# A change to a kernel

A Trainium2 kernel in raw Bass. Each change is traced through the code before it is run; then its result is given, and at the end why.

## The inputs

From the reference program:

~~~python
kernel_name = 'mk_gnn_ffn_d1_gnn_r32_4f9da9'
~~~

The reference program's inputs, by name, type and shape:

~~~text
x: float32 [3125, 256]
src: int32 [53125]
dst: int32 [53125]
L0_gnn_W_self: float32 [256, 256]
L0_gnn_W_neigh: float32 [256, 256]
L0_gnn_b: float32 [256]
L0_ffn_gate_w: float32 [256, 16]
L0_ffn_gate_b: float32 [16]
L0_ffn_w1: float32 [16, 256, 512]
L0_ffn_b1: float32 [16, 512]
L0_ffn_w2: float32 [16, 512, 256]
L0_ffn_b2: float32 [16, 256]
L0_ffn_gamma: float32 [256]
L0_ffn_beta: float32 [256]
~~~

## The kernel

This version passes the check below. Parts that the changes do not touch are left out, as marked.

~~~python
import concourse.bass as bass
from concourse import mybir
from contextlib import ExitStack
N = 3125
D = 256
E = 53125
NEXP = 16
F = 512
EPS = 1e-5
P = 128
KC = D // P
FC = F // P
BT = 125
NB = N // BT
GB = 5
NG = NB // GB
GT = GB * BT
ET = -(-E // P)
TPR = 8
ER = ET // TPR
ETP = ET + 8
QT = 4
QR = 4
RING = QT * QR
NIT = ET // RING
LAG = 2
AGGW = N + P + 9
FAR = 1.0e6
NWIN = -(-N // P)
WSS = 16.0
WS1 = 16.0
WS2 = 64.0
NITEM = NEXP + (2 * N - NEXP) // P
SKIP = 1 << 20
ARENA = 7680
NTHR = -(-N // P)
def build(nc, x, src, dst, w_self, w_neigh, gnn_b, gate_w, gate_b, w1, b1, w2, b2, gamma, beta, out):
    f32, f16, i32, u32 = mybir.dt.float32, mybir.dt.float16, mybir.dt.int32, mybir.dt.uint32
    ALU = mybir.AluOpType
    ACT = mybir.ActivationFunctionType
    AX = mybir.AxisListType
    ctx = ExitStack()
    with ctx:
        def sb(name, shape, dt=f32):
            return ctx.enter_context(nc.sbuf_tensor(name, shape, dt))
        def sem(name):
            return ctx.enter_context(nc.semaphore(name))
        def dram(name, shape, dt=f32):
            return nc.dram_tensor(name, shape, dt, kind="Internal").ap()
# ... lines 50 to 55 left out
        AGG = sb("AGG", [P, KC + 1, AGGW])
# ... lines 57 to 84 left out
        def part(words):
            a = at[0]
            at[0] += words
            assert at[0] <= ARENA, at[0]
            return arena[:, a:a + words]
        pro = W2[:, :, :, :, :].rearrange("p e s c f -> p (e s c f)").bitcast(f32)
        X = pro[0:BT, 0:NB * D].rearrange("p (b d) -> p b d", d=D)
        H = pro[0:BT, NB * D:2 * NB * D].rearrange("p (b d) -> p b d", d=D)
        pr1 = W1[:, :, :, :, :].rearrange("p e s c f -> p (e s c f)").bitcast(f32)
        H16 = pr1[0:BT, 0:NB * D].bitcast(f16).rearrange("p (b a d) -> p b a d", a=2, d=D)
        o = NB * D
        L = TPR * P
        srow = pr1[0:ER, o:o + L].bitcast(i32)
        drow = pr1[0:ER, o + L:o + 2 * L].bitcast(i32)
        drow2 = pr1[0:ER, o + 2 * L:o + 3 * L].bitcast(i32)
        srowf = pr1[0:ER, o + 3 * L:o + 4 * L]
        drowf = pr1[0:ER, o + 4 * L:o + 5 * L]
        drowf2 = pr1[0:ER, o + 5 * L:o + 6 * L]
        o += 6 * L
        wsf = pr1[:, o:o + KC * D].rearrange("p (k d) -> p k d", d=D)
# ... lines 105 to 109 left out
        tmp0 = [pr1[0:BT, a:a + NB] for a in (o + 290, o + 320)]
        bmin = pr1[0:ER, o + 350:o + 351]
        bmax = pr1[0:ER, o + 351:o + 352]
        bad = pr1[0:ER, o + 352:o + 353]
        badf = pr1[0:1, o + 353:o + 354]
        lateness = pr1[0:1, o + 354:o + 355]
# ... lines 116 to 121 left out
        wstg2 = W2[:, NEXP - 1, :, :, :].rearrange("p s c f -> p (s c f)").bitcast(f32)
        srcT = part(ET)
        relT = part(ETP)
        base_row = part(ER).bitcast(i32)
        stage = part(RING).bitcast(i32).rearrange("p (h u) -> p h u", u=QT)
# ... lines 127 to 138 left out
        BK = NB * 2
        CH = BK // NG
# ... lines 141 to 145 left out
        AFTER_GT = N + 1
        ag = [AFTER_GT]
        def spare(words):
            a = ag[0]
            ag[0] += words
            assert ag[0] <= (KC + 1) * AGGW, ag[0]
            return agg_f[:, a:a + words]
# ... lines 153 to 183 left out
        WPLACE = 2 * KC * F + 4 * FC * D
# ... lines 185 to 188 left out
        part(4 * D + 4 + 4 * P + 2 * 4 + 2 * FC + 2 * F + 2 * F + 4 * D)
        XX3 = [part(GB * 2 * D)]
        a = AFTER_GT + WPLACE
        w1_f = W1[:, :, :, :, :].rearrange("p e s c f -> p (e s c f)").bitcast(f32)
        w2_f = W2[:, :, :, :, :].rearrange("p e s c f -> p (e s c f)").bitcast(f32)
        late = [f[:, s * GB * 2 * D:(s + 1) * GB * 2 * D] for f in (w1_f, w2_f) for s in range(6)]
        XX3 += late[0:NG - 1]
        XX3 = [z.rearrange("p (b a d) -> p b a d", a=2, d=D) for z in XX3]
        late = late[NG - 1:]
        Z = [z.rearrange("p (b k d) -> p b k d", k=2, d=D) for z in late[0:NG]]
        late = late[NG:]
        Y = [late[c // 2][:, c % 2 * GB * D:(c % 2 + 1) * GB * D].rearrange("p (b d) -> p b d", d=D) for c in range(NG)]
# ... lines 201 to 203 left out
        at[0] = 0
        stats3 = part(GB * 6).rearrange("p (b s) -> p b s", s=6)
        mv3 = [part(GB * 2)[0:BT, :].rearrange("p (b s) -> p b s", s=2) for _ in range(2)]
        rstd3 = [part(GB)[0:BT, :] for _ in range(2)]
        nmr3 = [part(GB)[0:BT, :] for _ in range(2)]
        tmp3 = [part(GB)[0:BT, :] for _ in range(2)]
        PS = ctx.enter_context(nc.psum_tensor("PS", [P, 8, 512], f32))
        p_agg = [PS[:, b * (KC + 1):(b + 1) * (KC + 1), 0:P] for b in range(2)]
# ... lines 212 to 225 left out
        consts_made = sem("consts_made")
        edges_loaded = sem("edges_loaded")
        edge_pads = sem("edge_pads")
        x_loaded = [sem(f"x_loaded{c}") for c in range(NG)]
        h_made = sem("h_made")
        h_hi = sem("h_hi")
        h_lo = sem("h_lo")
        h_lo_dve = sem("h_lo_dve")
# ... lines 234 to 242 left out
        waits_passed = sem("waits_passed")
        rows_ready = sem("rows_ready")
        edge_T = sem("edge_T")
        edge_out = sem("edge_out")
# ... lines 247 to 290 left out
        gT_copied = sem("gT_copied")
        tail_loaded = sem("tail_loaded")
        delta = sem("delta")
        expd = sem("expd")
        ohs_made = sem("ohs_made")
        pos_made = sem("pos_made")
        counted = sem("counted")
        item_cols = sem("item_cols")
        item_T = sem("item_T")
        items_ready = sem("items_ready")
        xs_in = [sem(f"xs_in{s}") for s in range(4)]
        x16_made = sem("x16_made")
        x16_copied = sem("x16_copied")
        meta_taken = sem("meta_taken")
        w1_copied = sem("w1_copied")
        w2_copied = sem("w2_copied")
        l1_done = sem("l1_done")
        relu_done = sem("relu_done")
        hi_split = sem("hi_split")
        h_split = sem("h_split")
        l2_done = sem("l2_done")
        yo_ready = sem("yo_ready")
        yo_out = [sem(f"yo_out{s}") for s in range(4)]
        zx_loaded = [sem(f"zx_loaded{q}") for q in range(NG)]
        z_added = sem("z_added")
        summed = sem("summed")
        scaled = sem("scaled")
        stats_made = sem("stats_made")
        normed = sem("normed")
        out_ready = sem("out_ready")
        out_stored = sem("out_stored")
        out_b = out.rearrange("(c b p) d -> c p b d", p=BT, b=GB)
        POOL_LOW = 3
        BANKED = [slice(b, min(b + 2, GB)) for b in range(0, GB, 2)]
        HT = TPR // 2
        x_b = x.rearrange("(c b p) d -> c p b d", p=BT, b=GB)
        h_b = h_tab.rearrange("(c b p) d -> c p b d", p=BT, b=GB)
        DMA = 16
        def carry(engine):
            engine.sem_inc(waits_passed, 1)
        def counted_link(engine, signal, base):
            n = [0]
            def link(ins, alone=False):
                n[0] += 1
                ins.then_inc(signal, 1)
                engine.wait_ge(signal, base + n[0])
                if alone:
                    carry(engine)
            return link, n
        def rsqrt(v, link, var, tmp, y):
            link(v.tensor_scalar(tmp[0], var, EPS, None, ALU.add))
            link(v.tensor_scalar(tmp[1].bitcast(i32), tmp[0].bitcast(i32), 1, None, ALU.logical_shift_right))
            link(v.tensor_scalar(y.bitcast(i32), tmp[1].bitcast(i32), -1.0, float(0x5F3759DF), ALU.mult, ALU.add))
            for _ in range(3):
                link(v.scalar_tensor_tensor(tmp[1], y, -0.5, y, ALU.mult, ALU.mult))
                link(v.tensor_tensor(tmp[1], tmp[1], tmp[0], ALU.mult))
                link(v.scalar_tensor_tensor(y, tmp[1], 1.5, y, ALU.add, ALU.mult))
        def run_item(job, n, ahead, m):
            k = n + ahead
            if m is not None:
                job(k % 4, m + k // 4)
            elif 0 <= k < NITEM:
                job(k % 4, k // 4)
        block = ctx.enter_context(nc.Block())
        SPANS = [(0, LAG, "both", None), (LAG, LAG + 1, "both", "first"), (LAG + 1, NEXP - 1, "both", "block"),
                 (NEXP - 1, NEXP, "last w1", "block"), (NEXP, NIT - 1, None, "block"), (NIT - 1, NIT, None, "last")]
        LATE = [(0, 1, None, False, False), (1, LAG + 1, "both", False, False), (LAG + 1, LAG + 2, "both", True, False),
                (LAG + 2, NEXP, "both", True, True), (NEXP, NEXP + 1, "last w1", True, True), (NEXP + 1, NIT, None, True, True)]
        @block.sync
        def _(sp):
            full = ER - 1
            rest = E - full * L
            sp.wait_ge(edge_pads, 3)
            for t, a in ((srow, src), (drow, dst), (drow2, dst)):
                sp.dma_start(t[0:full, :], a[0:full * L].rearrange("(r c) -> r c", c=L)).then_inc(edges_loaded, DMA)
                sp.dma_start(t[full:ER, 0:rest], a[full * L:E].rearrange("(r c) -> r c", r=1)).then_inc(edges_loaded, DMA)
            for c in range(NG):
                sp.dma_start(X[:, c * GB:(c + 1) * GB, :], x_b[c]).then_inc(x_loaded[c], DMA)
            for t, a in ((wsf, w_self.rearrange("(k p) d -> p k d", p=P)),
                         (wnf, w_neigh.rearrange("(k p) d -> p k d", p=P)),
# ... lines 371 to 376 left out
            for c in range(NG):
                if c < POOL_LOW:
                    sp.wait_ge(h_lo, c + 1)
                else:
                    sp.wait_ge(h_lo_dve, c - POOL_LOW + 1)
                sp.dma_start(h_b[c], H16[:, c * GB:(c + 1) * GB, :, :].rearrange("p b a d -> p b (a d)")).then_inc(h_stored, DMA)
            sp.wait_ge(h_stored, NG * DMA)
            sp.wait_ge(edge_out, 6)
# ... lines 385 to 390 left out
            def block_load(j):
                sp.wait_ge(hT_made, j + 1)
                sp.dma_start(hx_h[0:BT, :, :], h_tab[bass.ds(j * BT, BT), :].rearrange("p (a d) -> p a d", a=2)).then_inc(hxh_loaded, DMA)
                sp.wait_ge(x1_made, j + 1)
                sp.dma_start(hx_x[0:BT, :], x[bass.ds(j * BT, BT), :]).then_inc(hxx_loaded, DMA)
            def block_store(j):
                sp.wait_ge(x1_ready, j + 1)
                sp.dma_start(xx_tab[bass.ds(j * BT, BT), :].rearrange("p (a d) -> p a d", a=2), xx[0:BT, :, :]).then_inc(xx_stored, DMA)
                sp.wait_ge(xt_lo, j + 1)
                carry(sp)
                sp.dma_start(xh_tab[bass.ds(j * BT, BT), :].rearrange("p (a d) -> p a d", a=2), xh[0:BT, :, :]).then_inc(xh_stored, DMA)
# ... lines 402 to 414 left out
                    if own:
                        block_load(i - LAG)
                    if own in ("block", "last"):
                        block_store(i - LAG - 1)
            block_load(NB - 1)
            block_store(NB - 2)
            block_store(NB - 1)
            sp.wait_ge(logits_out, NB)
            sp.wait_ge(xx_stored, (NB + 1) * DMA)
            sp.wait_ge(xh_stored, (NB + 1) * DMA)
            sp.dma_start(wstg3.rearrange("p (c d) -> p c d", d=D),
                         w2[NEXP - 1, :, :].rearrange("(c p) d -> p c d", p=P)).then_inc(w2_loaded, DMA)
            def xx_load(q):
                sp.dma_start(XX3[q][0:BT, :, :, :],
                             xx_tab[q * GT:(q + 1) * GT, :].rearrange("(b p) (a d) -> p b a d", p=BT, a=2)).then_inc(zx_loaded[q], DMA)
            sp.wait_ge(w2_lo, NEXP + 1)
            sp.wait_ge(x16_made, 4)
            xx_load(0)
            sp.dma_start(b2s, b2).then_inc(tail_loaded, DMA)
            sp.dma_start(gamma_b, gamma.rearrange("(a d) -> a d", a=1).to_broadcast([BT, D])).then_inc(tail_loaded, DMA)
            sp.wait_ge(w2_copied, NITEM)
            xx_load(1)
            for s in range(4):
                sp.wait_ge(yo_out[s], NITEM // 4 * DMA)
            for q in range(NG):
                if q >= 2:
                    xx_load(q)
                sp.dma_start(Z[q][0:BT, :, :, :],
                             z_tab[2 * q * GT:2 * (q + 1) * GT, :].rearrange("(b p k) d -> p b k d", p=BT, k=2)).then_inc(zx_loaded[q], DMA)
            for q in range(NG):
                sp.wait_ge(out_ready, q + 1)
                sp.dma_start(out_b[q], Y[q][0:BT, :, :]).then_inc(out_stored, DMA)
            sp.wait_ge(out_stored, NG * DMA)
        @block.gpsimd
        def _(pool):
            g = nc.gpsimd
            g.iota(iota[:, :], [[1, P]], base=0, channel_multiplier=0, allow_small_or_imprecise_dtypes=True).then_inc(consts_made, 1)
            g.iota(iotap[:, :], [[0, 1]], base=0, channel_multiplier=1, allow_small_or_imprecise_dtypes=True).then_inc(consts_made, 1)
            g.iota(need[0:1, 1:ER + 1], [[BT, NIT], [0, 2]], base=-BT * (LAG - 1), channel_multiplier=0,
                   allow_small_or_imprecise_dtypes=True).then_inc(consts_made, 1)
            g.memset(ident[:, :], 0.0).then_inc(consts_made, 1)
            g.memset(lower[:, :], 0.0).then_inc(consts_made, 1)
            g.memset(bias_one[:, :], WSS).then_inc(consts_made, 1)
            g.memset(ones16[:, :], 1.0).then_inc(consts_made, 1)
            pool.wait_ge(consts_made, 3)
            g.memset(need[0:1, 0:1], 0.0).then_inc(consts_made, 1)
            pool.wait_ge(consts_made, 8)
            g.affine_select(out=ident[:, :], in_=ident[:, :], compare_op=ALU.not_equal, fill=1.0,
                            base=0, pattern=[[-1, P]], channel_multiplier=1).then_inc(consts_made, 1)
            g.affine_select(out=lower[:, :], in_=lower[:, :], compare_op=ALU.is_ge, fill=1.0,
                            base=0, pattern=[[-1, BT]], channel_multiplier=1).then_inc(consts_made, 1)
            g.tensor_copy(iota16[:, :], iota[:, :]).then_inc(consts_made, 1)
            pool.wait_ge(consts_made, 11)
            g.tensor_copy(ident16[:, :], ident[:, :]).then_inc(consts_made, 1)
            g.tensor_copy(lower16[:, :], lower[:, :]).then_inc(consts_made, 1)
            pool.wait_ge(edges_loaded, 6 * DMA)
            g.tensor_copy(srowf, srow).then_inc(rows_ready, 1)
            g.memset(AGG[:, :, :], 0.0).then_inc(consts_made, 1)
            for c in range(POOL_LOW):
                bs = slice(c * GB, (c + 1) * GB)
                pool.wait_ge(h_hi, c + 1)
                g.tensor_tensor(H16[:, bs, 1, :], H[:, bs, :], H16[:, bs, 0, :], ALU.subtract).then_inc(h_lo, 1)
            pool.wait_ge(h_stored, NG * DMA)
            pool.wait_ge(flag_ready, 1)
# ... lines 479 to 500 left out
            for c in range(NG):
                js = slice(c * CH, (c + 1) * CH)
                pool.wait_ge(eq_made, c + 1)
                if c >= 2:
# ... lines 505 to 507 left out
                if c == 0:
                    g.tensor_tensor(oh2, oh2, wt.unsqueeze(3).to_broadcast([BT, NB, 2, NEXP]), ALU.mult).then_inc(gate_step, 1)
                    pool.wait_ge(gate_step, 1)
                    g.tensor_tensor(gates, oh2[:, :, 0, :], oh2[:, :, 1, :], ALU.add).then_inc(gates_made, 1)
            def fetch(s, m):
                n = 4 * m + s
                pool.wait_ge(x16_copied, n + 1)
                carry(pool)
                g.tensor_copy(idx[:, s:s + 1], tok_of[:, bass.ds(n, 1)]).then_inc(idx_made, 1)
                pool.wait_ge(idx_made, n + 1)
                carry(pool)
                g.indirect_dma_start(xsr[:, s, :].bitcast(f16), None, xh_tab[:, :],
                                     bass.IndirectOffsetOnAxis(ap=idx[:, s:s + 1], axis=0)).then_inc(xs_in[s], DMA)
            def take(s, m):
                if not (isinstance(m, int) and m == 0):
                    pool.wait_ge(yo_out[s], DMA * m)
                carry(pool)
                g.tensor_copy(meta[:, s, :], meta_of[:, bass.ds(4 * m + s, 1), :].rearrange("p n w -> p (n w)")).then_inc(meta_taken, 1)
            def send(s, m):
                pool.wait_ge(yo_ready, 4 * m + s + 3)
                carry(pool)
                g.indirect_dma_start(z_tab[:, :], bass.IndirectOffsetOnAxis(ap=meta[:, s, 0:1].bitcast(i32), axis=0),
                                     yo[:, s, :], None, bounds_check=2 * N - 1, oob_is_err=False).then_inc(yo_out[s], DMA)
            def pool_step(n, m=None):
                for job, ahead in ((fetch, 6), (send, 0), (take, 2)):
                    run_item(job, n, ahead, m)
            pool.wait_ge(tok_of_made, 1)
            for n in range(-6, 4):
                if n == -2:
                    pool.wait_ge(meta_of_made, 2)
                pool_step(n)
            with pool.Fori(1, NITEM // 4 - 2) as m:
                for s in range(4):
                    pool_step(s, m)
            for n in range(NITEM - 8, NITEM):
                pool_step(n)
            def add_x1(q):
                pool.wait_ge(scaled, q + 1)
                g.tensor_tensor(Y[q][0:BT, :, :], Y[q][0:BT, :, :], XX3[q][0:BT, :, 0, :], ALU.add).then_inc(out_ready, 1)
            def add_z(q):
                pool.wait_ge(zx_loaded[q], 2 * DMA)
                for bs in BANKED:
                    g.tensor_tensor(Z[q][0:BT, bs, 0, :], Z[q][0:BT, bs, 0, :], Z[q][0:BT, bs, 1, :], ALU.add).then_inc(z_added, 1)
            for q in range(NG - 1):
                add_z(q)
            add_x1(0)
            add_z(NG - 1)
            for q in range(1, NG):
                add_x1(q)
        @block.scalar
        def _(act):
            a = nc.scalar
            act.wait_ge(edge_T, 1)
            a.activation(srcT[:, 0:ET].rearrange("p (r j) -> p j r", j=TPR), PS[:, 0:TPR, 0:ER], ACT.Copy).then_inc(edge_out, 1)
            a.activation(relT[:, 0:ET].rearrange("p (r j) -> p j r", j=TPR), PS[:, 0:TPR, P:P + ER], ACT.Copy).then_inc(edge_out, 1)
            a.activation(base_row[0:1, :], PS[0:1, 0, 2 * P:2 * P + ER], ACT.Copy).then_inc(edge_out, 1)
            a.activation(b1T[:, :], PS[:, 2, 2 * P:2 * P + NEXP * FC], ACT.Copy).then_inc(edge_out, 1)
            for c in range(NG):
                bs = slice(c * GB, (c + 1) * GB)
                act.wait_ge(h_made, c + 1)
                a.activation(H16[:, bs, 0, :], H[:, bs, :], ACT.Copy).then_inc(h_hi, 1)
            act.wait_ge(edge_out, 6)
            act.wait_ge(h_stored, NG * DMA)
            act.wait_ge(flag_ready, 1)
            flag = act.value_load(irregular[0:1, 0:1], min_val=0, max_val=1)
            with act.If(flag == 1):
                with act.Fori(0, NWIN) as w:
                    with act.Fori(0, ER) as r:
                        act.wait_ge(fb_done, ER * w + r + 1)
                        a.activation(stage[:, 0:2, :], srcT[:, bass.ds(TPR * r, TPR)].rearrange("p (h u) -> p h u", u=QT),
                                     ACT.Copy).then_inc(fb_staged, 1)
                act.wait_ge(fb_done, ER * NWIN + 1)
            def stage_quad(i, s):
                act.wait_ge(quads_done, QR * i + s + 1)
                a.activation(stage[:, s, :], srcT[:, bass.ds(RING * i + QT * s, QT)], ACT.Copy).then_inc(stage_ready, 1)
            def hT_out(j):
                act.wait_ge(hT_made, j + 2)
                a.activation(hT, p_hT[:, :, :, 0:BT], ACT.Copy).then_inc(hT_copied, 1)
            def xt_high(j):
                act.wait_ge(xt_made, j + 1)
                act.wait_ge(xh_stored, DMA * (j + 1))
                a.activation(xh[0:BT, 0, :], xx[0:BT, 1, :], ACT.Copy).then_inc(xt_hi, 1)
            def xtT_out(j):
                act.wait_ge(xtT_made, j + 1)
                a.activation(xtT, p_xT[:, :, 0:BT], ACT.Copy).then_inc(xtT_copied, 1)
            for lo, hi, weights, first, second in LATE:
                with act.Fori(lo, hi) as i:
                    stage_quad(i, 0)
                    if second:
                        xt_high(i - LAG - 2)
                    stage_quad(i, 1)
# ... lines 599 to 602 left out
                    if weights == "both":
                        act.wait_ge(w1_loaded, DMA * i)
                        a.activation(W1[:, bass.ds(i - 1, 1), 0, :, :].rearrange("p e k f -> p (e k f)"), wstg1, ACT.Copy, scale=WS1).then_inc(w1_hi, 1)
                    if weights == "last w1":
                        act.wait_ge(w1_loaded, DMA * NEXP)
                        act.wait_ge(w1_lo, NEXP)
                        a.activation(W1[:, NEXP - 1, 0, :, :].rearrange("p k f -> p (k f)"), wstg2, ACT.Copy, scale=WS1).then_inc(w1_hi, 1)
                    stage_quad(i, 2)
                    stage_quad(i, 3)
                    if weights == "both":
                        act.wait_ge(w2_loaded, DMA * i)
                        a.activation(W2[:, bass.ds(i - 1, 1), 0, :, :].rearrange("p e c d -> p (e c d)"), wstg2, ACT.Copy, scale=WS2).then_inc(w2_hi, 1)
            xt_high(NB - 3)
            hT_out(NB - 2)
# ... lines 617 to 625 left out
            act.wait_ge(w1_lo, NEXP + 1)
            a.activation(W2[:, NEXP - 1, 0, :, :].rearrange("p c d -> p (c d)"), wstg3, ACT.Copy, scale=WS2).then_inc(w2_hi, 1)
            act.wait_ge(gT_made, 1)
            a.activation(gT, p_gT[:, 0:NB, 0:BT], ACT.Copy).then_inc(gT_copied, 1)
            def x_out(s, m):
                n = 4 * m + s
                act.wait_ge(x16_made, n + 1)
                act.wait_ge(l1_done, n + 1)
                a.activation(xT[:, s % 2, :, :, :], p_x16[s % 2], ACT.Copy).then_inc(x16_copied, 1)
            def relu(s, m):
                n = 4 * m + s
                act.wait_ge(l1_done, n + 3)
                act.wait_ge(w1_copied, n + 1)
                act.wait_ge(h_split, n + 1)
                for c in range(FC):
                    ins = a.activation(hr[:, s % 2, c * P:(c + 1) * P], p_h[s % 2][:, c * P:(c + 1) * P], ACT.Relu,
                                       bias=b1e[:, s % 2, c:c + 1], scale=1.0 / WS1)
                ins.then_inc(relu_done, 1)
            def high(s, m):
                n = 4 * m + s
                act.wait_ge(relu_done, n + 3)
                act.wait_ge(l2_done, n + 1)
                a.activation(hh[:, s % 2, :], hr[:, s % 2, :], ACT.Copy).then_inc(hi_split, 1)
            def weigh(s, m):
                n = 4 * m + s
                act.wait_ge(l2_done, n + 3)
                act.wait_ge(meta_taken, n + 1)
                if not (isinstance(m, int) and m == 0):
                    act.wait_ge(yo_out[s], DMA * m)
                a.activation(yo[:, s, :], p_y[s % 2], ACT.Copy, scale=meta[:, s, 1:2]).then_inc(yo_ready, 1)
            act.wait_ge(items_ready, 1)
            act.sem_inc(relu_done, 2)
            act.sem_inc(yo_ready, 2)
            act.sem_inc(x16_copied, 4)
            def act_step(n, m=None):
                for job, ahead in ((x_out, 3), (relu, 2), (high, 2), (weigh, 0)):
                    run_item(job, n, ahead, m)
# ... lines 663 to 669 left out
            for q in range(NG):
                act.wait_ge(stats_made, q + 1)
                for b in range(GB):
                    ins = a.activation(Y[q][0:BT, b, :], p_sum[q % 2][:, b, :], ACT.Identity,
                                       bias=nmr3[q % 2][:, b:b + 1], scale=rstd3[q % 2][:, b:b + 1])
                ins.then_inc(normed, 1)
        @block.tensor
        def _(pe):
            t = nc.tensor
            pe.wait_ge(consts_made, 14)
            pe.wait_ge(rows_ready, 3)
            for j in range(TPR):
                t.transpose(PS[:, j, 0:ER], srowf[:, j * P:(j + 1) * P], ident[0:ER, 0:ER])
                t.transpose(PS[:, j, P:P + ER], drowf[:, j * P:(j + 1) * P], ident[0:ER, 0:ER])
            t.transpose(PS[0:1, 0, 2 * P:2 * P + ER], bmin, ident[0:ER, 0:ER])
            t.transpose(PS[0:1, 1, 2 * P:2 * P + ER], bad, ident[0:ER, 0:ER])
            pe.wait_ge(const_loaded, 7 * DMA)
            ins = t.transpose(PS[:, 2, 2 * P:2 * P + NEXP * FC], b1rows, ident[0:NEXP * FC, 0:NEXP * FC])
# ... lines 688 to 690 left out
            def tile_sums(bank, s, u, h, first, last):
                p = p_agg[bank]
                for k in range(KC):
                    for a in range(2):
                        t.matmul(p[:, k, :], msg[:, s, u, a, k * P:(k + 1) * P], oh[:, h, u, :],
                                 start=(first and a == 0), stop=(last and a == 1))
                return t.matmul(p[:, KC, :], ones16[:, :], oh[:, h, u, :], start=first, stop=last)
# ... lines 698 to 708 left out
            def turn_h(j):
                pe.wait_ge(hxh_loaded, DMA * (j + 1))
                for a in range(2):
                    for k in range(KC):
                        ins = t.transpose(p_hT[:, a, k, 0:BT], hx_h[0:BT, a, k * P:(k + 1) * P], ident16[0:BT, 0:BT])
                ins.then_inc(hT_made, 1)
            def x1_sum(j):
                pe.wait_ge(hT_copied, j + 1)
                pe.wait_ge(x1_made, j + 1)
                t.matmul(p_x1, bias_one[:, :], brow[:, :], start=True, stop=False)
                for ha, wa in ((0, 0), (1, 0), (0, 1)):
                    for k in range(KC):
                        t.matmul(p_x1, hT[:, ha, k, :], ws[:, wa, k, :], start=False, stop=False)
                pe.wait_ge(mean_made, j + 1)
                for k in range(KC):
                    ins = t.matmul(p_x1, meanT[:, k, :], wn[:, k, :], start=False, stop=(k == KC - 1))
                ins.then_inc(x1_summed, 1)
            def turn_xt(j):
                pe.wait_ge(xt_made, j + 1)
                for k in range(KC):
                    ins = t.transpose(p_xT[:, k, 0:BT], xx[0:BT, 1, k * P:(k + 1) * P], ident[0:BT, 0:BT])
                ins.then_inc(xtT_made, 1)
            def gate(j):
                pe.wait_ge(xtT_copied, j + 1)
                for k in range(KC):
                    ins = t.matmul(p_lg, xtT[:, k, :], gw[:, k, :], start=(k == 0), stop=(k == KC - 1))
                ins.then_inc(logits, 1)
# ... lines 736 to 778 left out
            def turn(s, m):
                n = 4 * m + s
                pe.wait_ge(xs_in[s], DMA * (m + 1))
                pe.wait_ge(x16_copied, n + 3)
                v = xsr[:, s, :].bitcast(f16).rearrange("p (a k h) -> p a k h", a=2, k=KC)
                for h in range(2):
                    for k in range(KC):
                        ins = t.transpose(p_x16[s % 2][:, h, k, :], v[:, h, k, :], ident16[:, :])
                ins.then_inc(x16_made, 1)
            def up(s, m):
                n = 4 * m + s
                pe.wait_ge(w1_copied, n + 1)
                pe.wait_ge(x16_copied, n + 5)
                pe.wait_ge(relu_done, n + 1)
                for c in range(FC):
                    terms = [(wa, xa, k) for wa, xa in ((0, 0), (0, 1), (1, 0)) for k in range(KC)]
                    for y, (wa, xa, k) in enumerate(terms):
                        ins = t.matmul(p_h[s % 2][:, c * P:(c + 1) * P], w1e[:, s % 2, wa, k, c * P:(c + 1) * P],
                                       xT[:, s % 2, xa, k, :], start=(y == 0), stop=(y == len(terms) - 1))
                ins.then_inc(l1_done, 1)
            def down(s, m):
                n = 4 * m + s
                pe.wait_ge(w2_copied, n + 1)
                pe.wait_ge(h_split, n + 3)
                pe.wait_ge(yo_ready, n + 1)
                terms = [(h, wa, c) for h, wa in ((hh, 0), (hh, 1), (hl, 0)) for c in range(FC)]
                for y, (h, wa, c) in enumerate(terms):
                    ins = t.matmul(p_y[s % 2], h[:, s % 2, c * P:(c + 1) * P], w2e[:, s, wa, c, :],
                                   start=(y == 0), stop=(y == len(terms) - 1))
                ins.then_inc(l2_done, 1)
# ... lines 809 to 813 left out
            def pe_step(n, m=None):
                for job, ahead in ((turn, 3), (up, 2), (down, 0)):
                    run_item(job, n, ahead, m)
            for n in range(-3, 4):
                pe_step(n)
            with pe.Fori(1, NITEM // 4 - 1) as m:
                for s in range(4):
                    pe_step(s, m)
            for n in range(NITEM - 4, NITEM):
                pe_step(n)
            pe.wait_ge(tail_loaded, 2 * DMA)
            pe.wait_ge(yo_ready, NITEM + 2)
            for q in range(NG):
                s = q % 2
                pe.wait_ge(zx_loaded[q], 2 * DMA)
                if q >= 2:
                    pe.wait_ge(normed, q - 1)
                for b in range(GB):
                    pe.wait_ge(z_added, len(BANKED) * q + b // 2 + 1)
                    t.matmul(p_sum[s][:, b, :], ident[0:BT, 0:BT], XX3[q][0:BT, b, 1, :], start=True, stop=False)
                    t.matmul(p_sum[s][:, b, :], ident[0:BT, 0:BT], Z[q][0:BT, b, 0, :], start=False, stop=False)
                    ins = t.matmul(p_sum[s][:, b, :], gT[:, GB * q + b, :], b2s, start=False, stop=True)
                    if b % 2 == 1 or b == GB - 1:
                        ins.then_inc(summed, 1)
        @block.vector
        def _(dve):
            v = nc.vector
            v.memset(srow, 0).then_inc(edge_pads, 1)
            v.memset(drow, int(FAR)).then_inc(edge_pads, 1)
            v.memset(drow2, 0).then_inc(edge_pads, 1)
            link, n0 = counted_link(dve, dve_step, 0)
            dve.wait_ge(edges_loaded, 6 * DMA)
            v.tensor_copy(drowf, drow)
            link(v.tensor_copy(drowf2, drow2))
            link(v.tensor_reduce(bmin, drowf, AX.X, ALU.min))
            link(v.tensor_reduce(bmax, drowf2, AX.X, ALU.max))
            v.tensor_scalar(drowf, drowf, bmin, None, ALU.subtract).then_inc(rows_ready, 1)
            link(v.tensor_scalar(bmax, bmax, bmin, None, ALU.subtract))
            v.tensor_scalar(bad, bmax, float(P) - 0.5, None, ALU.is_gt).then_inc(rows_ready, 1)
            v.memset(relT[:, ET:ETP], FAR)
            for c in range(NG):
                dve.wait_ge(x_loaded[c], DMA)
                bs = range(c * GB, (c + 1) * GB)
                for b in bs:
                    ins = v.bn_stats(stats0[:, b, :], X[:, b, :])
                link(ins)
                for b in bs:
                    ins = v.bn_aggr(mv0[:, b, :], stats0[:, b, :])
            link(ins)
            rsqrt(v, link, mv0[:, :, 1], tmp0, rstd0)
            for c in range(NG):
                for b in range(c * GB, (c + 1) * GB):
                    ins = v.tensor_scalar(H[:, b, :], X[:, b, :], mv0[:, b, 0:1], rstd0[:, b:b + 1], ALU.subtract, ALU.mult)
                ins.then_inc(h_made, 1)
            for c in range(POOL_LOW, NG):
                bs = slice(c * GB, (c + 1) * GB)
                dve.wait_ge(h_made, c + 1)
                dve.wait_ge(h_hi, c + 1)
                v.tensor_tensor(H16[:, bs, 1, :], H[:, bs, :], H16[:, bs, 0, :], ALU.subtract).then_inc(h_lo_dve, 1)
            dve.wait_ge(const_loaded, 7 * DMA)
            v.tensor_scalar(wn[:, :, :], wnf, WSS, None, ALU.mult).then_inc(edge_out, 1)
            link(v.tensor_scalar(ws[:, 0, :, :], wsf, WSS, None, ALU.mult))
            v.scalar_tensor_tensor(ws[:, 1, :, :], wsf, WSS, ws[:, 0, :, :], ALU.mult, ALU.subtract).then_inc(edge_out, 1)
            dve.wait_ge(edge_out, 6)
            dve.wait_ge(consts_made, 14)
            v.tensor_reduce(badf, PS[0:1, 1, 2 * P:2 * P + ER], AX.X, ALU.max)
            link(v.tensor_tensor(late_row, need[:, 0:ER], PS[0:1, 0, 2 * P:2 * P + ER], ALU.subtract))
            link(v.tensor_reduce(lateness, late_row, AX.X, ALU.max))
            link(v.tensor_scalar(lateness, lateness, 0.5, None, ALU.is_gt))
            link(v.tensor_tensor(badf, badf, lateness, ALU.max))
            v.tensor_copy(irregular[:, :], badf).then_inc(flag_ready, 1)
            dve.wait_ge(flag_ready, 1)
            def onehots(r, h, signal):
                v.tensor_tensor(oh[:, h, :, :], iota16[:, :].unsqueeze(1).to_broadcast([P, QT, P]),
                                relT[:, bass.ds(TPR * r + QT * h, QT)].unsqueeze(2).to_broadcast([P, QT, P]),
                                ALU.is_equal).then_inc(signal, 1)
            flag = dve.value_load(irregular[0:1, 0:1], min_val=0, max_val=1)
            with dve.If(flag == 1):
                dve.sem_inc(fb_done, 1)
                dve.sem_inc(fb_moved, 1)
                with dve.Fori(0, NWIN) as w:
                    with dve.Fori(0, ER) as r:
                        dve.wait_ge(fb_moved, 2 * w + 1)
                        base = dve.value_load(base_row[0:1, bass.ds(r, 1)], min_val=0, max_val=N)
                        dve.wait_ge(fb_done, ER * w + r + 1)
                        carry(dve)
                        onehots(r, 0, fb_oh)
                        onehots(r, 1, fb_oh)
                        dve.wait_ge(fb_sums, ER * w + r + 1)
                        win = AGG[:, :, bass.ds(base, P)]
                        v.tensor_tensor(win, win, p_agg[0], ALU.add).then_inc(fb_done, 1)
                    dve.wait_ge(fb_done, ER * w + ER + 1)
                    v.tensor_scalar(relT[:, 0:ET], relT[:, 0:ET], -float(P), None, ALU.add).then_inc(fb_moved, 1)
                    v.tensor_scalar(base_row[0:1, :], base_row[0:1, :], float(P), float(N), ALU.add, ALU.min).then_inc(fb_moved, 1)
                dve.wait_ge(fb_moved, 2 * NWIN + 1)
                v.memset(relT[:, 0:ET], FAR).then_inc(fb_moved, 1)
                dve.wait_ge(fb_moved, 2 * NWIN + 2)
            def quad_onehots(r, h, ahead):
                if ahead is not None:
                    dve.wait_ge(quads_done, ahead + 1 + QR)
                onehots(r, h, oh_ready)
            def add(i, g):
                r = 2 * i + g
                base = dve.value_load(base_row[0:1, bass.ds(r, 1)], min_val=0, max_val=N)
                dve.wait_ge(quads_done, 2 * r + 2 + QR)
                dve.wait_ge(adds_done, r + 2)
                win = AGG[:, :, bass.ds(base, P)]
                v.tensor_tensor(win, win, p_agg[g], ALU.add).then_inc(adds_done, 1)
            dve.sem_inc(adds_done, 2)
            quad_onehots(0, 0, None)
            quad_onehots(0, 1, None)
            def mean(j):
                link, _ = counted_link(dve, deg_step, 2 * j)
                link(v.tensor_scalar_max(deg, AGG[:, KC, bass.ds(j * BT, BT)], 1.0), alone=True)
                link(v.reciprocal(deg, deg))
                v.tensor_tensor(meanT, AGG[:, 0:KC, bass.ds(j * BT, BT)], deg.unsqueeze(1).to_broadcast([P, KC, BT]),
                                ALU.mult).then_inc(mean_made, 1)
            LN_STEPS = 15
            def x1_norm(j):
# ... lines 933 to 936 left out
                dve.wait_ge(xx_stored, DMA * (j + 1))
                v.scalar_tensor_tensor(x1, p_x1, 1.0 / WSS, hx_x[0:BT, :], ALU.mult, ALU.add).then_inc(x1_made, 1)
                dve.wait_ge(x1_made, j + 2)
                carry(dve)
                link(v.bn_stats(stats, x1), alone=True)
                link(v.bn_aggr(mv, stats))
                rsqrt(v, link, mv[:, 1:2], tmp, rstd)
                v.tensor_scalar(xt, x1, mv[:, 0:1], rstd, ALU.subtract, ALU.mult).then_inc(xt_made, 1)
                dve.wait_ge(xt_made, j + 1)
                v.tensor_tensor(x1, x1, beta_b[:, :], ALU.add).then_inc(x1_ready, 1)
                dve.sem_inc(ln_step, LN_STEPS - n[0])
            def xt_low(j):
                dve.wait_ge(xt_hi, j + 1)
                v.tensor_tensor(xh[0:BT, 1, :], xx[0:BT, 1, :], xh[0:BT, 0, :], ALU.subtract).then_inc(xt_lo, 1)
            def gate_out(j):
                dve.wait_ge(logits, j + 1)
                v.tensor_tensor(lg[:, :], p_lg, gb_b[:, :], ALU.add).then_inc(logits_out, 1)
                dve.wait_ge(logits_out, j + 1)
                dve.wait_ge(top_out, 2 * j + 2)
                carry(dve)
                v.max(m8[:, :], lg[:, :]).then_inc(top_step, 1)
                dve.wait_ge(top_step, 2 * j + 1)
                carry(dve)
# ... lines 960 to 964 left out
            for lo, hi, weights, own in SPANS:
                with dve.Fori(lo, hi) as i:
                    quad_onehots(2 * i + 1, 0, QR * i)
                    quad_onehots(2 * i + 1, 1, QR * i + 1)
                    add(i, 0)
                    if own:
                        dve.wait_ge(adds_done, 2 * i + 3)
# ... lines 972 to 976 left out
                    if weights == "both":
                        dve.wait_ge(w1_hi, i + 1)
                        w = W1[:, bass.ds(i, 1), :, :, :].rearrange("p e a k f -> p (e a) (k f)")
                        v.scalar_tensor_tensor(w[:, 1, :], wstg1, WS1, w[:, 0, :], ALU.mult, ALU.subtract).then_inc(w1_lo, 1)
                    if weights == "last w1":
                        dve.wait_ge(w1_hi, NEXP)
                        w = W1[:, NEXP - 1, :, :, :].rearrange("p a k f -> p a (k f)")
                        v.scalar_tensor_tensor(w[:, 1, :], wstg2, WS1, w[:, 0, :], ALU.mult, ALU.subtract).then_inc(w1_lo, 1)
                    if own in ("block", "last"):
                        gate_out(i - LAG - 1)
                    if own == "last":
                        x1_norm(i - LAG)
                    else:
                        quad_onehots(2 * i + 2, 1, QR * i + 3)
                    add(i, 1)
                    if weights == "both":
                        dve.wait_ge(w2_hi, i + 1)
                        w = W2[:, bass.ds(i, 1), :, :, :].rearrange("p e a c d -> p (e a) (c d)")
                        v.scalar_tensor_tensor(w[:, 1, :], wstg2, WS2, w[:, 0, :], ALU.mult, ALU.subtract).then_inc(w2_lo, 1)
                    if own and own != "last":
                        x1_norm(i - LAG)
# ... lines 998 to 1002 left out
            by_expert = lambda ap: ap.rearrange("p (e b) -> p e b", b=NB)
            v.tensor_scalar(thr, iota[:, 0:NTHR], float(P), None, ALU.mult)
            link(v.memset(keep, 1.0))
            link(v.memset(by_expert(keep)[:, :, 0], 0.0))
# ... lines 1007 to 1010 left out
            dve.wait_ge(top_out, 2 * NB + 2)
            v.tensor_tensor(dl, val[:, :, 1], val[:, :, 0], ALU.subtract).then_inc(delta, 1)
            link(v.tensor_tensor(oh2, iota[0:BT, 0:NEXP].unsqueeze(1).unsqueeze(1).to_broadcast([BT, NB, 2, NEXP]),
                                 idxf[:, :, :].unsqueeze(3).to_broadcast([BT, NB, 2, NEXP]), ALU.is_equal))
            link(v.tensor_tensor(by_expert(ohs), oh2[:, :, 0, :].rearrange("p b e -> p e b"),
                                 oh2[:, :, 1, :].rearrange("p b e -> p e b"), ALU.add))
            link(v.tensor_tensor_scan(incl, keep, ohs, 0.0, ALU.mult, ALU.add))
            v.tensor_tensor(excl, incl, ohs, ALU.subtract).then_inc(ohs_made, 1)
            dve.wait_ge(expd, 1)
            link(v.tensor_scalar_add(dl, e1, 1.0))
# ... lines 1021 to 1025 left out
            link(v.tensor_tensor(cmp1, cnt.unsqueeze(2).to_broadcast([P, NEXP, NTHR]),
                                 thr.unsqueeze(1).to_broadcast([P, NEXP, NTHR]), ALU.is_gt))
            link(v.tensor_reduce(ntile, cmp1, AX.X, ALU.add))
            link(v.tensor_tensor_scan(pincl, ones16[:, 0:NEXP], ntile, 0.0, ALU.mult, ALU.add))
            link(v.tensor_tensor(cmp2, pincl, ntile, ALU.subtract))
            link(v.tensor_scalar(cmp2, cmp2, float(P), None, ALU.mult))
            dve.wait_ge(pos_made, 1)
            link(v.tensor_tensor(by_expert(posb), by_expert(p_pos), cmp2[0:BT, :].unsqueeze(2).to_broadcast([BT, NEXP, NB]), ALU.add))
            link(v.tensor_tensor(prod, oh2, by_expert(posb).rearrange("p e b -> p b e").unsqueeze(2).to_broadcast([BT, NB, 2, NEXP]), ALU.mult))
            link(v.tensor_reduce(slotf.rearrange("p (b k) -> p b k", k=2), prod, AX.X, ALU.add))
            link(v.tensor_copy(sloti, slotf))
            link(v.tensor_scalar(sloti, sloti, P.bit_length() - 1, None, ALU.logical_shift_right))
# ... lines 1038 to 1040 left out
            dve.wait_ge(xh_stored, (NB + 1) * DMA)
            v.scalar_tensor_tensor(rowf, itemf, -float(P), slotf, ALU.mult, ALU.add).then_inc(slots_made, 1)
            dve.wait_ge(slots_made, 1)
            link(v.tensor_scalar(cmp2, pincl, iotap[:, :], None, ALU.is_le))
            link(v.tensor_reduce(scr[:, 2:3], cmp2, AX.X, ALU.add))
            v.tensor_scalar_min(scr[:, 0:1], scr[:, 2:3], float(NEXP - 1)).then_inc(item_cols, 1)
            for c in range(NG):
                js = slice(c * CH, (c + 1) * CH)
                if c >= 2:
                    dve.wait_ge(pv_made, 2 * (c - 1))
# ... lines 1051 to 1057 left out
            dve.wait_ge(chunk_done, NG)
            link(v.tensor_scalar(tok_of[:, 0:NITEM], p_meta[:, 0, :], -1.0, 0.0, ALU.add, ALU.max))
            v.tensor_scalar(tok_of[:, 0:NITEM], tok_of[:, 0:NITEM], 1, None, ALU.logical_shift_right).then_inc(tok_of_made, 1)
            link(v.tensor_scalar(skip, p_meta[:, 0, :], 0.5, float(SKIP), ALU.is_lt, ALU.mult))
            v.scalar_tensor_tensor(meta_of[:, 0:NITEM, 0].bitcast(i32), p_meta[:, 0, :], -1.0, skip, ALU.add, ALU.add).then_inc(meta_of_made, 1)
            v.tensor_copy(meta_of[:, 0:NITEM, 1], p_meta[:, 1, :]).then_inc(meta_of_made, 1)
            dve.wait_ge(w2_hi, NEXP)
            w = W2[:, NEXP - 1, :, :, :].rearrange("p a c d -> p a (c d)")
            v.scalar_tensor_tensor(w[:, 1, :], wstg3, WS2, w[:, 0, :], ALU.mult, ALU.subtract).then_inc(w2_lo, 1)
            dve.wait_ge(items_ready, 1)
            base2 = n0[0] + n1[0]
            def load_w(s, m):
                n = 4 * m + s
                e = dve.value_load(items[0:1, bass.ds(n, 1)], min_val=0, max_val=NEXP - 1)
                dve.wait_ge(l1_done, n + 1)
                dve.wait_ge(relu_done, n + 1)
                v.tensor_copy(b1e[:, s % 2, :], b1T[:, bass.ds(e * FC, FC)])
                v.tensor_copy(w1e[:, s % 2, :, :, :].rearrange("p a k f -> p (a k f)"),
                              W1[:, bass.ds(e, 1), :, :, :].rearrange("p e a k f -> p (e a k f)")).then_inc(w1_copied, 1)
                if not (isinstance(m, int) and m == 0):
                    dve.wait_ge(l2_done, 4 * (m - 1) + s + 3)
                v.tensor_copy(w2e[:, s, :, :, :].rearrange("p a c d -> p (a c d)"),
                              W2[:, bass.ds(e, 1), :, :, :].rearrange("p e a c d -> p (e a c d)")).then_inc(w2_copied, 1)
            def split(s, m):
                n = 4 * m + s
                dve.wait_ge(hi_split, n + 1)
                v.tensor_tensor(hl[:, s % 2, :], hr[:, s % 2, :], hh[:, s % 2, :], ALU.subtract).then_inc(h_split, 1)
            dve.wait_ge(gT_made, 1)
            dve.wait_ge(w2_lo, NEXP + 1)
            dve.sem_inc(h_split, 2)
            def dve_step_of(n, m=None):
                for job, ahead in ((load_w, 3), (split, 2)):
                    run_item(job, n, ahead, m)
            for n in range(-3, 4):
                dve_step_of(n)
            with dve.Fori(1, NITEM // 4 - 1) as m:
                for s in range(4):
                    dve_step_of(s, m)
            for n in range(NITEM - 4, NITEM):
                dve_step_of(n)
            dve.wait_ge(tail_loaded, 2 * DMA)
            link, _ = counted_link(dve, dve_step, base2)
            for q in range(NG + 1):
                if q < NG:
                    s = q % 2
                    for b in range(GB):
                        dve.wait_ge(summed, len(BANKED) * q + b // 2 + 1)
                        ins = v.bn_stats(stats3[0:BT, b, :], p_sum[s][:, b, :])
                    link(ins)
                    for b in range(GB):
                        ins = v.bn_aggr(mv3[s][:, b, :], stats3[0:BT, b, :])
                    link(ins)
                    rsqrt(v, link, mv3[s][:, :, 1], tmp3, rstd3[s])
                    v.scalar_tensor_tensor(nmr3[s], mv3[s][:, :, 0], -1.0, rstd3[s], ALU.mult, ALU.mult).then_inc(stats_made, 1)
                if q >= 1:
                    y = Y[q - 1][0:BT, :, :]
                    dve.wait_ge(normed, q)
                    v.tensor_tensor(y, y, gamma_b[:, :].unsqueeze(1).to_broadcast([BT, GB, D]), ALU.mult).then_inc(scaled, 1)
_INS = ["x", "src", "dst", "L0_gnn_W_self", "L0_gnn_W_neigh", "L0_gnn_b", "L0_ffn_gate_w", "L0_ffn_gate_b",
        "L0_ffn_w1", "L0_ffn_b1", "L0_ffn_w2", "L0_ffn_b2", "L0_ffn_gamma", "L0_ffn_beta"]
def kernel(**inputs):
    import numpy as np
    import concourse.bacc as bacc
    from concourse import mybir as mb
    from concourse.bass_utils import run_bass_kernel_spmd
    nc = bacc.Bacc("TRN2", target_bir_lowering=False, num_devices=1)
    arrays, args = {}, []
    for name in _INS:
        a = np.ascontiguousarray(inputs[name])
        arrays[f"in_{name}"] = a
        args.append(nc.dram_tensor(f"in_{name}", a.shape, mb.dt.from_np(a.dtype), kind="ExternalInput").ap())
    args.append(nc.dram_tensor("out_0", (N, D), mb.dt.float32, kind="ExternalOutput").ap())
    build(nc, *args)
    r = run_bass_kernel_spmd(nc, [arrays], core_ids=[0])
    return r.results[0]["out_0"]
~~~

## The check

Each version is built for the chip and then run in the instruction-level simulator with its race detector on. The run must end, and the outputs must be finite and agree with the reference within bounds. A version can fail by a data race, a semaphore race, a deadlock, NaN or inf, wrong values, a read of memory that it has not written, or a refusal by the build. The simulator fills memory that was never written with NaN and refuses most reads of bytes that still belong to an earlier tile. The race detector takes semaphore waits and drains, with what follows from them, as order. Queue order serves between TensorE's matmuls and transposes, except in the row-tile case below; on another engine it does not order a compute instruction's write after an earlier compute instruction's read, whatever the distance. It also counts as data races, when nothing orders them, two engines on one PSUM bank and 32-partition quadrant, reads included; two matmuls from different row tiles of one tiling mode into one bank and quadrant; and two Pool instructions in which different Q7 cores both read or both write the same 16 partitions, the cores being counted from each operand's start partition. A wait on an engine's compute instruction covers its earlier compute instructions. Most reads of SBUF or PSUM bytes last written under another tensor's name are refused, padding included.

## Change 1, to the kernel above

~~~diff
--- before.py
+++ after.py
@@ -318,6 +318,7 @@
         stats_made = sem("stats_made")
         normed = sem("normed")
         out_ready = sem("out_ready")
+        out_last = sem("out_last")
         out_stored = sem("out_stored")
         out_b = out.rearrange("(c b p) d -> c p b d", p=BT, b=GB)
         POOL_LOW = 3
@@ -442,7 +443,10 @@
                 sp.dma_start(Z[q][0:BT, :, :, :],
                              z_tab[2 * q * GT:2 * (q + 1) * GT, :].rearrange("(b p k) d -> p b k d", p=BT, k=2)).then_inc(zx_loaded[q], DMA)
             for q in range(NG):
-                sp.wait_ge(out_ready, q + 1)
+                if q < NG - 1:
+                    sp.wait_ge(out_ready, q + 1)
+                else:
+                    sp.wait_ge(out_last, 1)
                 sp.dma_start(out_b[q], Y[q][0:BT, :, :]).then_inc(out_stored, DMA)
             sp.wait_ge(out_stored, NG * DMA)
         @block.gpsimd
@@ -552,7 +556,7 @@
                 add_z(q)
             add_x1(0)
             add_z(NG - 1)
-            for q in range(1, NG):
+            for q in range(1, NG - 1):
                 add_x1(q)
         @block.scalar
         def _(act):
@@ -842,15 +846,6 @@
             v.memset(drow, int(FAR)).then_inc(edge_pads, 1)
             v.memset(drow2, 0).then_inc(edge_pads, 1)
             link, n0 = counted_link(dve, dve_step, 0)
-            dve.wait_ge(edges_loaded, 6 * DMA)
-            v.tensor_copy(drowf, drow)
-            link(v.tensor_copy(drowf2, drow2))
-            link(v.tensor_reduce(bmin, drowf, AX.X, ALU.min))
-            link(v.tensor_reduce(bmax, drowf2, AX.X, ALU.max))
-            v.tensor_scalar(drowf, drowf, bmin, None, ALU.subtract).then_inc(rows_ready, 1)
-            link(v.tensor_scalar(bmax, bmax, bmin, None, ALU.subtract))
-            v.tensor_scalar(bad, bmax, float(P) - 0.5, None, ALU.is_gt).then_inc(rows_ready, 1)
-            v.memset(relT[:, ET:ETP], FAR)
             for c in range(NG):
                 dve.wait_ge(x_loaded[c], DMA)
                 bs = range(c * GB, (c + 1) * GB)
@@ -870,6 +865,15 @@
                 dve.wait_ge(h_made, c + 1)
                 dve.wait_ge(h_hi, c + 1)
                 v.tensor_tensor(H16[:, bs, 1, :], H[:, bs, :], H16[:, bs, 0, :], ALU.subtract).then_inc(h_lo_dve, 1)
+            dve.wait_ge(edges_loaded, 6 * DMA)
+            v.tensor_copy(drowf, drow)
+            link(v.tensor_copy(drowf2, drow2))
+            link(v.tensor_reduce(bmin, drowf, AX.X, ALU.min))
+            link(v.tensor_reduce(bmax, drowf2, AX.X, ALU.max))
+            v.tensor_scalar(drowf, drowf, bmin, None, ALU.subtract).then_inc(rows_ready, 1)
+            link(v.tensor_scalar(bmax, bmax, bmin, None, ALU.subtract))
+            v.tensor_scalar(bad, bmax, float(P) - 0.5, None, ALU.is_gt).then_inc(rows_ready, 1)
+            v.memset(relT[:, ET:ETP], FAR)
             dve.wait_ge(const_loaded, 7 * DMA)
             v.tensor_scalar(wn[:, :, :], wnf, WSS, None, ALU.mult).then_inc(edge_out, 1)
             link(v.tensor_scalar(ws[:, 0, :, :], wsf, WSS, None, ALU.mult))
@@ -1113,6 +1117,9 @@
                     y = Y[q - 1][0:BT, :, :]
                     dve.wait_ge(normed, q)
                     v.tensor_tensor(y, y, gamma_b[:, :].unsqueeze(1).to_broadcast([BT, GB, D]), ALU.mult).then_inc(scaled, 1)
+            dve.wait_ge(scaled, NG)
+            dve.wait_ge(zx_loaded[NG - 1], 2 * DMA)
+            v.tensor_tensor(y, y, XX3[NG - 1][0:BT, :, 0, :], ALU.add).then_inc(out_last, 1)
 _INS = ["x", "src", "dst", "L0_gnn_W_self", "L0_gnn_W_neigh", "L0_gnn_b", "L0_ffn_gate_w", "L0_ffn_gate_b",
         "L0_ffn_w1", "L0_ffn_b1", "L0_ffn_w2", "L0_ffn_b2", "L0_ffn_gamma", "L0_ffn_beta"]
 def kernel(**inputs):
~~~

### Trace

1. Hunks in order.
   - Semaphore `out_last` is added.
   - SP's store loop waits on `out_last` >= 1 for q=4 and on `out_ready` >= q+1 for q=0..3.
   - Pool's last loop becomes `range(1, NG - 1)`, so `add_x1(4)` is gone.
   - On DVE, the edge-row block is removed from its place before the LayerNorm loop. It holds the `edges_loaded` wait, `drowf`, `drowf2`, `bmin`, `bmax`, `bad`, two `rows_ready` increments and the `relT` pad memset.
   - The same block is inserted after the `h_lo_dve` loop.
   - On DVE's tail, waits on `scaled` >= 5 and `zx_loaded[4]` >= 32 are added, then an add of `XX3[4][0:BT, :, 0, :]` into `y` with `out_last` +1.

2. Constants: N=3125, BT=125, NB=25, GB=5, NG=5. Chunks are c=0..4, and `POOL_LOW = 3` leaves c=3 and c=4 to DVE.

3. Output counts. Pool's `add_x1` runs for q=0, then for 1, 2, 3, so `out_ready` reaches 4. SP waits for 1, 2, 3, 4 and then for `out_last` 1. No printed wait asks `out_ready` for 5. This closes.

4. Is the tail add ordered after the gamma multiply it follows? At q=5 of `range(NG + 1)`, `y = Y[4][0:BT, :, :]`, and its multiply makes `scaled` 5. `dve.wait_ge(scaled, NG)` waits for exactly that, so both the read and the overwrite are ordered on DVE. The name `y` still holds Y[4].

5. Who writes `XX3[4]`? SP's `xx_load(4)` and the Z[4] load each add 16 to `zx_loaded[4]`. The wait for 32 needs both in full. Both operands are fp32 SBUF starting at partition 0, with shape [125, 5, 256], and are legal for VectorE. PE reads half 1 of `XX3[4]`, while the add reads half 0 and writes Y. SP's store waits for `out_last`. This closes.

6. `counted_link` counts in moved order. `link` counts at trace time, and the increments follow the same program order on the one `dve_step`. The targets stay consecutive, and the total `n0[0]` is unchanged. Closes.

7. The moved block's producers. The pads are written by the three memsets, SP waits for `edge_pads` 3, and the loads bring `edges_loaded` to 96. SP issues these loads before the X loads with no wait on DVE's later work. The inputs are ready, so the operands are not the concern.

8. Who waits on the moved block? It supplies two `rows_ready` increments: the `drowf` subtract and the `bad` compare. Pool's `g.tensor_copy(srowf, srow)` supplies one. PE has `pe.wait_ge(rows_ready, 3)` ahead of its first transpose, so it needs both DVE increments before any transpose.

9. What does PE feed? After those transposes, including `PS[:, 2, 2 * P:...]` from `b1rows`, `edge_T` is signalled. The increment itself falls in lines 688 to 690, which are left out. The printed consumer is ACT's first instruction, `act.wait_ge(edge_T, 1)`, followed by copies of exactly the PS regions those transposes write. PE stays at its `rows_ready` wait until 3.

10. What does DVE now need before the block? The h_made loop runs c=0..4, taking `h_made` to 5; it needs only X. Then, at c=3, comes `dve.wait_ge(h_made, 4)`, which is met, and `dve.wait_ge(h_hi, 4)`. Who raises `h_hi`? Only ACT's `a.activation(H16[:, bs, 0, :], H[:, bs, :], ACT.Copy).then_inc(h_hi, 1)`. That line sits in ACT's stream after the `edge_T` wait and the four edge copies.

11. Running the engines by hand:
    - Pool copies `srowf` (`rows_ready` = 1), clears AGG and waits for `h_hi` >= 1.
    - DVE finishes H and stops at `h_hi` >= 4 with `h_hi` = 0.
    - ACT stands at `edge_T` >= 1 with `edge_T` = 0.
    - PE stands at `rows_ready` >= 3 with the value 1.
    - SP soon stands at `h_lo` >= 1, which Pool cannot give.

    The cycle is DVE to ACT (`h_hi`), ACT to PE (`edge_T`), PE to DVE (`rows_ready`).

12. Could anything break the cycle? Each engine runs its own stream in order, so ACT cannot reach the `h_hi` copies past its wait. In the old order DVE gave both `rows_ready` increments before touching `h_hi`, so the cycle did not exist. The DVE text between the two places is printed in full and gives no `rows_ready`. A hidden `edge_T` increment elsewhere would let ACT read untransposed PSUM; nothing printed suggests one.

13. The remaining place is the `relT` pad memset. It is now later but still before DVE's own `edge_out` and `flag_ready` waits, and its columns ET..ETP are disjoint from ACT's `0:ET`. It adds no earlier failure.

14. Weighing: the output-side hunks close by `scaled`, `zx_loaded[4]` and `out_last`. The moved block closes a three-engine wait cycle that holds on every schedule and is met in the prologue, before any output. The forecast is a deadlock.

Verdict before the run: it deadlocks (chance of passing: 2 in 100).

### Result

The version deadlocked.

~~~text
DeadlockException: Deadlock detected!
simulate(): machine quiescent with 53 timeline(s) still parked — deadlock:
  core 0 I-1476: parked on SemWait { wait: SyncWait { sync_type: semaphore, id: 130, ant_name: Some("rows_ready"), wait_mode: sem_ge_imm, wait_value: Some(3), wait_reg: None }, receive_overhead_ns: 29 }
  core 0 I-1493: parked on Devic
~~~

## Trying a fix

Steps 8 to 12 found it: the message's PE wait, `rows_ready` at least 3, needs two DVE increments placed behind `h_hi`. The message is cut after it. The patch puts the block before DVE's first `h_hi` wait; directly after the `h_made` loop keeps it behind LayerNorm.

~~~diff
--- before.py
+++ after.py
@@ -861,9 +861,4 @@
                     ins = v.tensor_scalar(H[:, b, :], X[:, b, :], mv0[:, b, 0:1], rstd0[:, b:b + 1], ALU.subtract, ALU.mult)
                 ins.then_inc(h_made, 1)
-            for c in range(POOL_LOW, NG):
-                bs = slice(c * GB, (c + 1) * GB)
-                dve.wait_ge(h_made, c + 1)
-                dve.wait_ge(h_hi, c + 1)
-                v.tensor_tensor(H16[:, bs, 1, :], H[:, bs, :], H16[:, bs, 0, :], ALU.subtract).then_inc(h_lo_dve, 1)
             dve.wait_ge(edges_loaded, 6 * DMA)
             v.tensor_copy(drowf, drow)
@@ -875,4 +870,9 @@
             v.tensor_scalar(bad, bmax, float(P) - 0.5, None, ALU.is_gt).then_inc(rows_ready, 1)
             v.memset(relT[:, ET:ETP], FAR)
+            for c in range(POOL_LOW, NG):
+                bs = slice(c * GB, (c + 1) * GB)
+                dve.wait_ge(h_made, c + 1)
+                dve.wait_ge(h_hi, c + 1)
+                v.tensor_tensor(H16[:, bs, 1, :], H[:, bs, :], H16[:, bs, 0, :], ALU.subtract).then_inc(h_lo_dve, 1)
             dve.wait_ge(const_loaded, 7 * DMA)
             v.tensor_scalar(wn[:, :, :], wnf, WSS, None, ALU.mult).then_inc(edge_out, 1)
~~~

DVE now needs only `x_loaded`, its own `dve_step` and `edges_loaded` before it brings `rows_ready` to 3, so PE can reach `edge_T` and ACT its `h_hi` copies. The `link` order, its total and all thresholds stay the same. The tail add is ordered by `scaled` and `zx_loaded[4]`. The remaining risk is an overlap between `stats0`, `mv0` or `rstd0`, placed in left-out lines, and the moved block's outputs; that is unlikely. Chance of passing: 93 in 100.

The patched version passed the check.

The run confirms that the moved block deadlocked only by standing behind DVE's `h_hi` wait, and that the placement in left-out lines does no harm; it was not run on a chip. The patch cures the fault. It gives up having the two `h_lo_dve` subtracts ahead of the block. "DVE now needs only" overlooks Pool: DVE brings two of the three `rows_ready` increments, Pool's `srowf` copy the third. No run tested the tail hunks alone.

## Why change 1 failed

The deciding rule comes from the code: each engine runs its own stream in order, so a wait whose producer stands behind that same wait through other engines is never met. Before the change, DVE gave both of its increments before any `h_hi` wait, which protected these lines. The Trainium skill's hang page lists unsatisfiable semaphore waits as a cause of hangs, so a chip would hang too.

The trace in hindsight. The forecast was right, and by the real cause. Steps 10 and 11 decided it.

Step 9 is wrong in one word: ACT does not copy "exactly" the transposed regions, for the row made from `bad` in `PS[0:1, 1, 2 * P:2 * P + ER]` is read by DVE's `tensor_reduce` into `badf`, not by ACT. The cycle does not depend on it. Steps 9 and 12 rest on the left-out `edge_T` increment and say so; the deadlock, and the pass once the block stands before the `h_hi` wait, agree with that reading. The tail hunks of steps 3 to 5 cannot have decided the failing run, which stopped in the prologue; the patched version keeps them unchanged and passed.

To carry over. When a block that raises a semaphore is moved later on one engine, list every wait it now stands behind and follow each producer's own stream back, to see whether that producer waits, directly or through other engines, for the moved increments.
